# First version of a fused pre-LayerNorm graph-attention layer: five hand-synchronised engine programs, software-pipelined over 16 batches

A Trainium2 kernel in raw Bass, reviewed for correctness before it was run.

## The reference

~~~python
import numpy as np
import jax
import jax.numpy as jnp
def _softmax(x, axis=-1):
    return jax.nn.softmax(x, axis=axis)
def _gelu(x):
    return jax.nn.gelu(x, approximate=True)
def _silu(x):
    return jax.nn.silu(x)
def _sigmoid(x):
    return jax.nn.sigmoid(x)
def _layernorm(x, axis=-1, eps=1e-05):
    m = jnp.mean(x, axis=axis, keepdims=True)
    v = jnp.var(x, axis=axis, keepdims=True)
    return (x - m) / jnp.sqrt(v + eps)
def _scatter_add(tgt, idx, src, axis=0):
    return tgt.at[idx].add(src)
def _segment_sum(src, seg, n):
    return jax.ops.segment_sum(src, seg, n)
kernel_name = 'mk_adj_preln_d1_adj_r2_957e18'
def setup_inputs(seed: int=0):
    np.random.seed(seed)
    _w = jnp.asarray
    def _rec_inputs():
        import jax
        import jax.numpy as jnp
        _gk = jax.random.key(seed)
        x = -0.0002928 + 1 * jax.random.normal(jax.random.fold_in(_gk, 1), (16, 512, 256), jnp.float32)
        _a = jax.random.bernoulli(jax.random.fold_in(_gk, 2), 0.015625, (512, 512))
        _af = _a.astype(jnp.float32)
        adj = _af
        return (x, adj)
    x, adj = _rec_inputs()
    def _L0_gnn_setup():
        import jax, jax.numpy as jnp
        import numpy as np
        B, N, D, H = (4, 1024, 256, 8)
        HD = D // H
        key = jax.random.key(seed)
        ks = jax.random.split(key, 10)
        x = jax.random.normal(ks[0], (B, N, D), dtype=jnp.float32)
        adj = (jax.random.uniform(ks[1], (N, N)) < 0.1).astype(jnp.float32)
        s = 1.0 / np.sqrt(D)
        Wq = jax.random.normal(ks[2], (D, D), dtype=jnp.float32) * s
        Wk = jax.random.normal(ks[3], (D, D), dtype=jnp.float32) * s
        Wv = jax.random.normal(ks[4], (D, D), dtype=jnp.float32) * s
        Wo = jax.random.normal(ks[5], (D, D), dtype=jnp.float32) * s
        bq = jnp.zeros((D,), jnp.float32)
        bk = jnp.zeros((D,), jnp.float32)
        bv = jnp.zeros((D,), jnp.float32)
        bo = jnp.zeros((D,), jnp.float32)
        return {'x': x, 'adj': adj, 'Wq': Wq, 'bq': bq, 'Wk': Wk, 'bk': bk, 'Wv': Wv, 'bv': bv, 'Wo': Wo, 'bo': bo}
    _L0_gnn_all = _L0_gnn_setup()
    _L0_gnn_in = {k: v for k, v in _L0_gnn_all.items() if k in ('Wq', 'bq', 'Wk', 'bk', 'Wv', 'bv', 'Wo', 'bo')}
    del _L0_gnn_all
    return {'x': x, 'adj': adj, 'L0_gnn_Wq': _L0_gnn_in['Wq'], 'L0_gnn_bq': _L0_gnn_in['bq'], 'L0_gnn_Wk': _L0_gnn_in['Wk'], 'L0_gnn_bk': _L0_gnn_in['bk'], 'L0_gnn_Wv': _L0_gnn_in['Wv'], 'L0_gnn_bv': _L0_gnn_in['bv'], 'L0_gnn_Wo': _L0_gnn_in['Wo'], 'L0_gnn_bo': _L0_gnn_in['bo']}
def reference(x, adj, L0_gnn_Wq, L0_gnn_bq, L0_gnn_Wk, L0_gnn_bk, L0_gnn_Wv, L0_gnn_bv, L0_gnn_Wo, L0_gnn_bo):
    import jax
    import jax.numpy as jnp
    def _L0_gnn_ref(x, adj, Wq, bq, Wk, bk, Wv, bv, Wo, bo):
        import jax, jax.numpy as jnp
        import numpy as np
        B, N, D, H = (4, 1024, 256, 8)
        HD = D // H
        b, n, d = x.shape
        q = (x @ Wq + bq).reshape(b, n, H, HD)
        k = (x @ Wk + bk).reshape(b, n, H, HD)
        v = (x @ Wv + bv).reshape(b, n, H, HD)
        scores = jnp.einsum('bqhd,bkhd->bhqk', q, k) / jnp.sqrt(jnp.float32(HD))
        scores = scores + (1.0 - adj)[None, None, :, :] * -1000000000.0
        attn = jax.nn.softmax(scores, axis=-1)
        out = jnp.einsum('bhqk,bkhd->bqhd', attn, v).reshape(b, n, d)
        return out @ Wo + bo
    h = jnp.maximum(_layernorm(x, axis=-1), 0.0)
    x = x + _L0_gnn_ref(h, adj, L0_gnn_Wq, L0_gnn_bq, L0_gnn_Wk, L0_gnn_bk, L0_gnn_Wv, L0_gnn_bv, L0_gnn_Wo, L0_gnn_bo)
    return x
_drawn_inputs = setup_inputs
def setup_inputs(seed=0):
    import zlib
    import numpy as np
    out = dict(_drawn_inputs(seed))
    spreads = {'L0_gnn_bq': (0.0, 0.724),
     'L0_gnn_bk': (0.0, 0.8),
     'L0_gnn_bv': (0.0, 0.1),
     'L0_gnn_bo': (0.0, 0.1)}
    factors = {}
    for name, (base, spread) in spreads.items():
        noise = np.random.default_rng([zlib.crc32(name.encode()), seed]).standard_normal(out[name].shape)
        drawn = base * np.exp(spread * noise) if base else spread * noise
        out[name] = jnp.asarray(drawn.astype(out[name].dtype))
    for name, factor in factors.items():
        out[name] = (out[name] * factor).astype(out[name].dtype)
    return out
~~~

## The kernel

A first version; none has passed the check yet.

The kernel computes x + attention(relu(layernorm(x))) for 16 batches in one launch, with explicit semaphores and a 32-slot schedule per batch in which neighbouring batches overlap. The Q, K and V projections run as float32r matmuls on high/low splits. Q and K parts are stacked by DMA into a 128-row contraction, so one matmul per head and query tile gives the full product. Scores are kept negated so that one Vector instruction adds the mask and takes the row minimum. Probabilities are transposed on the tensor engine, and normalisation is applied after the value product through a spread of the reciprocal row sums.

~~~python
import math
from contextlib import ExitStack
import concourse.bass as bass
from concourse import mybir
HEADS = 8
MASKED = 1e9
EPS = 1e-5
def gnn_attention(nc, x, adj, Wq, bq, Wk, bk, Wv, bv, Wo, bo, out):
    fp32 = mybir.dt.float32
    fp32r = mybir.dt.float32r
    ALU = mybir.AluOpType
    ACT = mybir.ActivationFunctionType
    B, N, D = x.shape
    P = 128
    HD = D // HEADS
    TT = N // P
    DT = D // P
    G = P // HD
    UNITS = HEADS * TT
    GU = G * TT
    SCALE = 1.0 / math.sqrt(HD)
    LAG = 3
    SR = 4
    assert N == 512 and D == 256 and UNITS == 32 and GU == 16
    JOB_AT = {0: "cq1", 1: "ck1", 11: "ps1", 12: "cv0", 14: "cv1", 16: "nh0", 17: "nh1",
              21: "nq0", 22: "nk0", 24: "po0", 26: "po1", 28: "cs0"}
    JOBS = [j[1:] for j in JOB_AT.values()]
    BANK = {j: i % 2 for i, j in enumerate(JOBS)}
    OFFSET = {j[1:]: {"p": -1, "c": 0, "n": 1}[j[0]] for j in JOB_AT.values()}
    PV_AT = {4: (1, 0), 6: (1, 1), 8: (1, 2), 10: (1, 3), 20: (0, 0), 23: (0, 1), 25: (0, 2), 27: (0, 3)}
    x_tiles = x.rearrange("b (t p) d -> b p t d", p=P)
    out_tiles = out.rearrange("b (t p) d -> b p t d", p=P)
    ctx = ExitStack()
    with ctx:
        def sb(name, shape, dt=fp32):
            return ctx.enter_context(nc.sbuf_tensor(name, shape, dt))
        def sem(name):
            return ctx.enter_context(nc.semaphore(name))
        ident = sb("ident", [P, P])
        mask = sb("mask", [P, TT, N])
        w_raw = {w: sb(f"w{w}_raw", [P, DT, D]) for w in "qkvo"}
        w_hi = {w: sb(f"w{w}_hi", [P, DT, D], fp32r) for w in "qkv"}
        w_lo = {w: sb(f"w{w}_lo", [P, DT, D], fp32r) for w in "qkv"}
        b_col = {w: sb(f"b{w}_col", [P, DT]) for w in "qk"}
        bv_row = sb("bv_row", [P, D])
        bo_row = sb("bo_row", [P, D])
        x_in = sb("x_in", [P, TT, D])
        stats = sb("stats", [P, TT, 6])
        mean_var = sb("mean_var", [P, TT, 2])
        var_eps = sb("var_eps", [P, TT])
        minus_half = sb("minus_half", [P, TT])
        rs_guess = sb("rs_guess", [P, TT])
        rs_square = sb("rs_square", [P, TT])
        rs_error = sb("rs_error", [P, TT])
        rs_factor = sb("rs_factor", [P, TT])
        rstd = sb("rstd", [P, TT])
        normed = sb("normed", [P, TT, D])
        hT_hi = sb("hT_hi", [P, DT, N], fp32r)
        hT_lo = sb("hT_lo", [P, DT, N], fp32r)
        part_hi = {w: sb(f"{w}_hi", [P, N], fp32r) for w in "qk"}
        part_lo = {w: sb(f"{w}_lo", [P, N], fp32r) for w in "qk"}
        stack = {(w, g): sb(f"{w}_stack{g}", [P, G, N], fp32r) for w in "qk" for g in range(DT)}
        v_sb = sb("v_sb", [P, TT, D])
        scores = sb("scores", [P, SR, N])
        neg_max = sb("neg_max", [P, UNITS])
        probs = sb("probs", [P, SR, N])
        row_sum = sb("row_sum", [P, UNITS])
        row_inv = sb("row_inv", [P, UNITS])
        probsT = [sb(f"probsT{g}", [P, G, TT, N]) for g in range(DT)]
        inv_spread = [sb(f"inv_spread{g}", [P, N]) for g in range(DT)]
        attnT = [sb(f"attnT{g}", [P, N]) for g in range(DT)]
        x_res = sb("x_res", [P, TT, D])
        x_bias = sb("x_bias", [P, TT, D])
        y = sb("y", [P, TT, D])
        def bank(name):
            return ctx.enter_context(nc.psum_tensor(name, [P, N], fp32))
        ps_scores = [bank(f"ps_scores{i}") for i in range(2)]
        ps_turn = [bank(f"ps_turn{i}") for i in range(2)]
        ps_attn = [bank(f"ps_attn{g}") for g in range(DT)]
        ps_job = [bank(f"ps_job{i}") for i in range(2)]
        loaded = {n: sem(f"loaded_{n}") for n in ("adj", "w", "bias")}
        ident_ready = sem("ident_ready")
        consts_ready = sem("consts_ready")
        scaled_ready = sem("scaled_ready")
        split_hi_ready = sem("split_hi_ready")
        weights_ready = sem("weights_ready")
        x_loaded = sem("x_loaded")
        res_loaded = sem("res_loaded")
        stats_ready = sem("stats_ready")
        mean_var_ready = sem("mean_var_ready")
        rs_step = sem("rs_step")
        normed_ready = sem("normed_ready")
        res_ready = sem("res_ready")
        job_done = {j: sem(f"job_done_{j}") for j in JOBS}
        job_hi = {j: sem(f"job_hi_{j}") for j in JOBS if j[0] in "qkh"}
        job_taken = {j: sem(f"job_taken_{j}") for j in JOBS}
        stacked = {j: sem(f"stacked_{j}") for j in JOBS if j[0] in "qk"}
        scores_done = sem("scores_done")
        masked_ready = sem("masked_ready")
        probs_ready = sem("probs_ready")
        turned = sem("turned")
        turn_taken = [sem("turn_taken_dve"), sem("turn_taken_act")]
        inv_ready = [sem(f"inv_ready{g}") for g in range(DT)]
        attn_done = [sem(f"attn_done{g}") for g in range(DT)]
        attn_ready = [sem(f"attn_ready{g}") for g in range(DT)]
        stored = sem("stored")
        def job_before(b, j):
            at = (b - OFFSET[j]) * len(JOBS) + JOBS.index(j) - 2
            while at > -len(JOBS):
                before = JOBS[at % len(JOBS)]
                its = at // len(JOBS) + OFFSET[before]
                if 0 <= its < B:
                    return before, its
                at -= 2
            return j, -1
        def wait(eng, s, value):
            if not isinstance(value, int) or value > 0:
                eng.wait_ge(s, value)
        def whole(eng, body):
            body(-1, False, False, True)
            body(0, False, True, True)
            for b in range(1, B - 1):
                body(b, True, True, True)
            body(B - 1, True, True, False)
            body(B, True, False, False)
        block = ctx.enter_context(nc.Block())
        @block.sync
        def _(sp):
            sp.dma_start(x_in[:, :, :], x_tiles[0]).then_inc(x_loaded, 16)
            for w, src in zip("qkvo", (Wq, Wk, Wv, Wo)):
                sp.dma_start(w_raw[w][:, :, :], src.rearrange("(t p) n -> p t n", p=P)).then_inc(loaded["w"], 16)
            sp.dma_start(b_col["q"][:, :], bq.rearrange("(t p) -> p t", p=P),
                         allow_slow_non_contiguous=True).then_inc(loaded["bias"], 16)
            sp.dma_start(b_col["k"][:, :], bk.rearrange("(t p) -> p t", p=P),
                         allow_slow_non_contiguous=True).then_inc(loaded["bias"], 16)
            sp.dma_start(bv_row[:, :], bv.partition_broadcast(P)).then_inc(loaded["bias"], 16)
            sp.dma_start(bo_row[:, :], bo.partition_broadcast(P)).then_inc(loaded["bias"], 16)
            sp.dma_start(mask[:, :, :], adj.rearrange("(t p) k -> p t k", p=P)).then_inc(loaded["adj"], 16)
            def stack_up(job, b):
                w, g = job[0], int(job[1])
                wait(sp, scores_done, b * UNITS - (GU if g == 0 else 0))
                wait(sp, job_taken[job], b + 1)
                for r in range(G):
                    lo = r >= 2 if w == "q" else r % 2 == 1
                    src = (part_lo if lo else part_hi)[w]
                    for j in range(G):
                        sp.dma_start(stack[w, g][r * HD:(r + 1) * HD, j, :].bitcast(fp32),
                                     src[j * HD:(j + 1) * HD, :].bitcast(fp32)).then_inc(stacked[job], 16)
            def body(b, prev, cur, nxt):
                if nxt and cur:
                    wait(sp, normed_ready, (b + 1) * TT)
                    sp.dma_start(x_in[:, :, :], x_tiles[b + 1]).then_inc(x_loaded, 16)
                if prev:
                    wait(sp, res_ready, b - 1)
                    sp.dma_start(x_res[:, :, :], x_tiles[b - 1]).then_inc(res_loaded, 16)
                if cur:
                    stack_up("q1", b)
                    stack_up("k1", b)
                if nxt:
                    stack_up("q0", b + 1)
                    stack_up("k0", b + 1)
                if prev:
                    wait(sp, job_taken["o0"], b)
                    wait(sp, job_taken["o1"], b)
                    sp.dma_start(out_tiles[b - 1], y[:, :, :]).then_inc(stored, 16)
            whole(sp, body)
            sp.wait_ge(stored, 16 * B)
        @block.gpsimd
        def _(pool):
            pool.memset(ident[:, :], 0.0).then_inc(ident_ready, 1)
            pool.wait_ge(ident_ready, 1)
            pool.affine_select(out=ident[:, :], in_=ident[:, :], compare_op=ALU.not_equal, fill=1.0,
                               base=0, pattern=[[-1, P]], channel_multiplier=1).then_inc(ident_ready, 1)
            pool.memset(minus_half[:, :], -0.5).then_inc(consts_ready, 1)
            pool.wait_ge(consts_ready, 1)
            STEPS = 6
            def body(b, prev, cur, nxt):
                if nxt:
                    done = (b + 1) * STEPS
                    wait(pool, mean_var_ready, (b + 2) * TT)
                    pool.tensor_scalar(var_eps[:, :], mean_var[:, :, 1], EPS, None, ALU.add).then_inc(rs_step, 1)
                    wait(pool, rs_step, done + 1)
                    pool.tensor_tensor(rs_guess[:, :], var_eps[:, :], minus_half[:, :], ALU.pow).then_inc(rs_step, 1)
                    wait(pool, rs_step, done + 2)
                    pool.tensor_tensor(rs_square[:, :], rs_guess[:, :], rs_guess[:, :], ALU.mult).then_inc(rs_step, 1)
                    wait(pool, rs_step, done + 3)
                    pool.tensor_tensor(rs_error[:, :], rs_square[:, :], var_eps[:, :], ALU.mult).then_inc(rs_step, 1)
                    wait(pool, rs_step, done + 4)
                    pool.tensor_scalar(rs_factor[:, :], rs_error[:, :], -0.5, 1.5, ALU.mult, ALU.add).then_inc(rs_step, 1)
                    wait(pool, rs_step, done + 5)
                    pool.tensor_tensor(rstd[:, :], rs_guess[:, :], rs_factor[:, :], ALU.mult).then_inc(rs_step, 1)
                    wait(pool, rs_step, done + 6)
                    wait(pool, job_done["h1"], b + 1)
                    for t in range(TT):
                        pool.tensor_scalar(normed[:, t, :], x_in[:, t, :], mean_var[:, t, 0:1], rstd[:, t:t + 1],
                                           ALU.subtract, ALU.mult).then_inc(normed_ready, 1)
                if prev:
                    wait(pool, res_loaded, 16 * b)
                    wait(pool, job_taken["o1"], b - 1)
                    pool.wait_ge(loaded["bias"], 64)
                    pool.tensor_tensor(x_bias[:, :, :], x_res[:, :, :],
                                       bo_row[:, :].unsqueeze(1).to_broadcast([P, TT, D]), ALU.add).then_inc(res_ready, 1)
            whole(pool, body)
        @block.tensor
        def _(pe):
            pe.wait_ge(ident_ready, 2)
            pe.wait_ge(weights_ready, 3)
            def score(b, u):
                g, j, t = u // GU, u % GU // TT, u % TT
                if u % GU == 0:
                    wait(pe, stacked[f"q{g}"], (b + 1) * 16 * G * G)
                    wait(pe, stacked[f"k{g}"], (b + 1) * 16 * G * G)
                wait(pe, masked_ready, b * UNITS + u - 1)
                pe.matmul(ps_scores[u % 2][:, :], stack["q", g][:, j, t * P:(t + 1) * P], stack["k", g][:, j, :],
                          start=True, stop=True).then_inc(scores_done, 1)
            def turn(b, u):
                wait(pe, probs_ready, b * UNITS + u + 1)
                wait(pe, turn_taken[u % 2], b * UNITS // 2 + u // 2)
                for k in range(TT):
                    mm = pe.transpose(ps_turn[u % 2][:, k * P:(k + 1) * P], probs[:, u % SR, k * P:(k + 1) * P],
                                      ident[:, :])
                mm.then_inc(turned, 1)
            def attend(b, g, k):
                if k == 0:
                    for taken in turn_taken:
                        wait(pe, taken, b * UNITS // 2 + (g + 1) * GU // 2)
                    wait(pe, job_taken["v0"], b + 1)
                    wait(pe, job_taken["v1"], b + 1)
                    wait(pe, attn_ready[g], b)
                for j in range(G):
                    h = g * G + j
                    mm = pe.matmul(ps_attn[g][j * HD:(j + 1) * HD, :], v_sb[:, k, h * HD:(h + 1) * HD],
                                   probsT[g][:, j, k, :], start=(k == 0), stop=(k == TT - 1))
                if k == TT - 1:
                    mm.then_inc(attn_done[g], 1)
            def split_products(dst, pairs):
                todo = [(a, r) for (ah, al), (rh, rl) in pairs for a, r in ((ah, rh), (ah, rl), (al, rh))]
                for n, (a, r) in enumerate(todo):
                    mm = pe.matmul(dst, a, r, start=(n == 0), stop=(n == len(todo) - 1))
                return mm
            def job(b, j):
                kind, n = j[0], int(j[1])
                dst = ps_job[BANK[j]]
                before, its = job_before(b, j)
                wait(pe, job_taken[before], its + 1)
                if kind == "h":
                    wait(pe, normed_ready, (b + 1) * TT)
                    for t in range(TT):
                        mm = pe.transpose(dst[:, t * P:(t + 1) * P], normed[:, t, n * P:(n + 1) * P], ident[:, :])
                elif kind in "qk":
                    wait(pe, job_taken["h0"], b + 1)
                    wait(pe, job_taken["h1"], b + 1)
                    cols = slice(n * P, (n + 1) * P)
                    mm = split_products(dst[:, :], [((w_hi[kind][:, d, cols], w_lo[kind][:, d, cols]),
                                                     (hT_hi[:, d, :], hT_lo[:, d, :])) for d in range(DT)])
                elif kind == "v":
                    for i in range(2):
                        rows = slice((2 * n + i) * P, (2 * n + i + 1) * P)
                        mm = split_products(dst[:, i * D:(i + 1) * D],
                                            [((hT_hi[:, d, rows], hT_lo[:, d, rows]),
                                              (w_hi["v"][:, d, :], w_lo["v"][:, d, :])) for d in range(DT)])
                elif kind == "s":
                    wait(pe, inv_ready[n], b + 1)
                    for t in range(TT):
                        for i in range(G):
                            u = n * GU + i * TT + t
                            mm = pe.matmul(dst[i * HD:(i + 1) * HD, t * P:(t + 1) * P],
                                           row_inv[:, u:u + 1].to_broadcast([P, HD]), ident[:, :],
                                           start=True, stop=True)
                elif kind == "o":
                    for g in range(DT):
                        wait(pe, attn_ready[g], b + 1)
                    for i in range(2):
                        rows = slice((2 * n + i) * P, (2 * n + i + 1) * P)
                        for g in range(DT):
                            mm = pe.matmul(dst[:, i * D:(i + 1) * D], attnT[g][:, rows], w_raw["o"][:, g, :],
                                           start=(g == 0), stop=(g == DT - 1))
                mm.then_inc(job_done[j], 1)
            def body(b, prev, cur, nxt):
                there = {"p": prev, "c": cur, "n": nxt}
                for slot in range(UNITS):
                    if cur:
                        score(b, slot)
                    if slot < LAG and prev:
                        turn(b - 1, slot - LAG + UNITS)
                    if slot >= LAG and cur:
                        turn(b, slot - LAG)
                    if slot in PV_AT:
                        g, k = PV_AT[slot]
                        if prev and g == 1:
                            attend(b - 1, g, k)
                        if cur and g == 0:
                            attend(b, g, k)
                    if slot in JOB_AT and there[JOB_AT[slot][0]]:
                        j = JOB_AT[slot][1:]
                        job(b + OFFSET[j], j)
            whole(pe, body)
        @block.vector
        def _(dve):
            dve.wait_ge(loaded["w"], 64)
            dve.wait_ge(loaded["bias"], 64)
            dve.tensor_scalar(w_raw["q"][:, :, :], w_raw["q"][:, :, :], -SCALE, None, ALU.mult).then_inc(scaled_ready, 1)
            dve.tensor_scalar(b_col["q"][:, :], b_col["q"][:, :], -SCALE, None, ALU.mult).then_inc(scaled_ready, 1)
            dve.wait_ge(scaled_ready, 2)
            for n, w in enumerate("qkv"):
                dve.tensor_copy(w_hi[w][:, :, :], w_raw[w][:, :, :]).then_inc(split_hi_ready, 1)
                dve.wait_ge(split_hi_ready, n + 1)
                dve.tensor_tensor(w_lo[w][:, :, :], w_raw[w][:, :, :], w_hi[w][:, :, :].bitcast(fp32),
                                  ALU.subtract).then_inc(weights_ready, 1)
            dve.wait_ge(loaded["adj"], 16)
            dve.tensor_scalar(mask[:, :, :], mask[:, :, :], 1.0, -MASKED, ALU.subtract, ALU.mult).then_inc(scaled_ready, 1)
            dve.wait_ge(scaled_ready, 3)
            def masked(b, u):
                wait(dve, scores_done, b * UNITS + u + 1)
                wait(dve, probs_ready, b * UNITS + u - SR + 1)
                dve.tensor_tensor_reduce(scores[:, u % SR, :], ps_scores[u % 2][:, :], mask[:, u % TT, :], 1.0, 3e38,
                                         ALU.add, ALU.min, neg_max[:, u:u + 1]).then_inc(masked_ready, 1)
            def take_turned(b, u):
                g, j, t = u // GU, u % GU // TT, u % TT
                wait(dve, turned, b * UNITS + u + 1)
                if u % GU == 0:
                    wait(dve, attn_done[g], b)
                dve.tensor_copy(probsT[g][:, j, :, t * P:(t + 1) * P],
                                ps_turn[u % 2][:, :].rearrange("p (k q) -> p k q", q=P)).then_inc(turn_taken[0], 1)
            def low_part(b, j):
                w, g = j[0], int(j[1])
                wait(dve, job_hi[j], b + 1)
                dve.scalar_tensor_tensor(out=part_lo[w][:, :], in0=ps_job[BANK[j]][:, :], scalar=b_col[w][:, g:g + 1],
                                         in1=part_hi[w][:, :].bitcast(fp32), op0=ALU.add,
                                         op1=ALU.subtract).then_inc(job_taken[j], 1)
            def low_h(b, j):
                d = int(j[1])
                wait(dve, job_hi[j], b + 1)
                dve.scalar_tensor_tensor(out=hT_lo[:, d, :], in0=ps_job[BANK[j]][:, :], scalar=0.0,
                                         in1=hT_hi[:, d, :].bitcast(fp32), op0=ALU.max,
                                         op1=ALU.subtract).then_inc(job_taken[j], 1)
            def take_v(b, j):
                n = int(j[1])
                wait(dve, job_done[j], b + 1)
                wait(dve, attn_done[1], b)
                dve.tensor_tensor(v_sb[:, 2 * n:2 * n + 2, :], ps_job[BANK[j]][:, :].rearrange("p (t n) -> p t n", n=D),
                                  bv_row[:, :].unsqueeze(1).to_broadcast([P, 2, D]), ALU.add).then_inc(job_taken[j], 1)
            def invert(b, g):
                wait(dve, probs_ready, b * UNITS + (g + 1) * GU)
                wait(dve, job_done[f"s{g}"], b)
                dve.reciprocal(row_inv[:, g * GU:(g + 1) * GU], row_sum[:, g * GU:(g + 1) * GU]).then_inc(inv_ready[g], 1)
            def normalize(b, g):
                wait(dve, attn_done[g], b + 1)
                wait(dve, job_taken[f"s{g}"], b + 1)
                wait(dve, job_done["o1"], b)
                dve.tensor_tensor(attnT[g][:, :], ps_attn[g][:, :], inv_spread[g][:, :], ALU.mult).then_inc(attn_ready[g], 1)
            def take_out(b, j):
                n = int(j[1])
                wait(dve, job_done[j], b + 1)
                wait(dve, res_ready, b + 1)
                wait(dve, stored, b * 16)
                dve.tensor_tensor(y[:, 2 * n:2 * n + 2, :], ps_job[BANK[j]][:, :].rearrange("p (t n) -> p t n", n=D),
                                  x_bias[:, 2 * n:2 * n + 2, :], ALU.add).then_inc(job_taken[j], 1)
            def moments(b, t):
                if t == 0:
                    wait(dve, x_loaded, (b + 1) * 16)
                    wait(dve, normed_ready, b * TT)
                dve.bn_stats(stats[:, t, :], x_in[:, t, :]).then_inc(stats_ready, 1)
            def aggregate(b, t):
                wait(dve, stats_ready, b * TT + t + 1)
                dve.bn_aggr(mean_var[:, t, :], stats[:, t, :]).then_inc(mean_var_ready, 1)
            def body(b, prev, cur, nxt):
                for slot in range(UNITS):
                    if cur:
                        masked(b, slot)
                    u = (slot - LAG) % UNITS
                    if u % 2 == 0:
                        if slot < LAG and prev:
                            take_turned(b - 1, u)
                        if slot >= LAG and cur:
                            take_turned(b, u)
                    if slot == 2 and cur:
                        low_part(b, "q1")
                    if slot == 3 and cur:
                        low_part(b, "k1")
                    if slot == 4 and prev:
                        invert(b - 1, 1)
                    if 5 <= slot < 5 + TT and nxt:
                        moments(b + 1, slot - 5)
                    if 6 <= slot < 6 + TT and nxt:
                        aggregate(b + 1, slot - 6)
                    if slot == 13 and prev:
                        normalize(b - 1, 1)
                    if slot == 13 and cur:
                        take_v(b, "v0")
                    if slot == 15 and cur:
                        take_v(b, "v1")
                    if slot == 18 and nxt:
                        low_h(b + 1, "h0")
                    if slot == 19 and nxt:
                        low_h(b + 1, "h1")
                    if slot == 20 and cur:
                        invert(b, 0)
                    if slot == 23 and nxt:
                        low_part(b + 1, "q0")
                    if slot == 24 and nxt:
                        low_part(b + 1, "k0")
                    if slot == 25 and prev:
                        take_out(b - 1, "o0")
                    if slot == 27 and prev:
                        take_out(b - 1, "o1")
                    if slot == 30 and cur:
                        normalize(b, 0)
            whole(dve, body)
        @block.scalar
        def _(act):
            act.wait_ge(scaled_ready, 2)
            def exponential(b, u):
                wait(act, masked_ready, b * UNITS + u + 1)
                wait(act, turned, b * UNITS + u - SR + 1)
                if u % GU == 0:
                    wait(act, inv_ready[u // GU], b)
                act.activation(probs[:, u % SR, :], scores[:, u % SR, :], ACT.Exp, bias=neg_max[:, u:u + 1],
                               scale=-1.0, accum_out=row_sum[:, u:u + 1]).then_inc(probs_ready, 1)
            def take_turned(b, u):
                g, j, t = u // GU, u % GU // TT, u % TT
                wait(act, turned, b * UNITS + u + 1)
                if u % GU == 1:
                    wait(act, attn_done[g], b)
                act.activation(probsT[g][:, j, :, t * P:(t + 1) * P],
                               ps_turn[u % 2][:, :].rearrange("p (k q) -> p k q", q=P),
                               ACT.Copy).then_inc(turn_taken[1], 1)
            def high_part(b, j):
                w, g = j[0], int(j[1])
                wait(act, job_done[j], b + 1)
                wait(act, stacked[f"{w}{1 - g}"], (b + g) * 16 * G * G)
                act.activation(part_hi[w][:, :], ps_job[BANK[j]][:, :], ACT.Identity,
                               bias=b_col[w][:, g:g + 1]).then_inc(job_hi[j], 1)
            def high_h(b, j):
                d = int(j[1])
                wait(act, job_done[j], b + 1)
                wait(act, job_done["v1"], b)
                act.activation(hT_hi[:, d, :], ps_job[BANK[j]][:, :], ACT.Relu).then_inc(job_hi[j], 1)
            def take_spread(b, g):
                j = f"s{g}"
                wait(act, job_done[j], b + 1)
                wait(act, attn_ready[g], b)
                act.activation(inv_spread[g][:, :], ps_job[BANK[j]][:, :], ACT.Copy).then_inc(job_taken[j], 1)
            def body(b, prev, cur, nxt):
                for slot in range(UNITS):
                    if cur:
                        exponential(b, slot)
                    u = (slot - LAG) % UNITS
                    if u % 2 == 1:
                        if slot < LAG and prev:
                            take_turned(b - 1, u)
                        if slot >= LAG and cur:
                            take_turned(b, u)
                    if slot == 1 and cur:
                        high_part(b, "q1")
                    if slot == 2 and cur:
                        high_part(b, "k1")
                    if slot == 12 and prev:
                        take_spread(b - 1, 1)
                    if slot == 17 and nxt:
                        high_h(b + 1, "h0")
                    if slot == 18 and nxt:
                        high_h(b + 1, "h1")
                    if slot == 22 and nxt:
                        high_part(b + 1, "q0")
                    if slot == 23 and nxt:
                        high_part(b + 1, "k0")
                    if slot == 29 and cur:
                        take_spread(b, 0)
            whole(act, body)
_INS = ['x', 'adj', 'L0_gnn_Wq', 'L0_gnn_bq', 'L0_gnn_Wk', 'L0_gnn_bk', 'L0_gnn_Wv', 'L0_gnn_bv', 'L0_gnn_Wo',
        'L0_gnn_bo']
def kernel(**inputs):
    import numpy as _np
    import concourse.bacc as _bacc
    from concourse import mybir as _mybir
    from concourse.bass_utils import run_bass_kernel_spmd as _run
    nc = _bacc.Bacc("TRN2", target_bir_lowering=False, num_devices=1)
    arrays, args = {}, []
    for name in _INS:
        a = _np.ascontiguousarray(inputs[name])
        arrays[f"in_{name}_dram"] = a
        args.append(nc.dram_tensor(f"in_{name}_dram", a.shape, _mybir.dt.from_np(a.dtype), kind="ExternalInput").ap())
    args.append(nc.dram_tensor("out_0_dram", arrays["in_x_dram"].shape, _mybir.dt.float32, kind="ExternalOutput").ap())
    gnn_attention(nc, *args)
    r = _run(nc, [arrays], core_ids=[0])
    return r.results[0]["out_0_dram"]
~~~

## The check

The check is the build for the chip, then a run in the instruction-level simulator with its race detector on. The run must end, and the outputs must be finite and agree with the reference within bounds. The ways it can end:

A. it passes
B. a data race: two accesses to the same memory (SBUF, PSUM or DRAM) that nothing orders, a PSUM bank conflict among them
C. a semaphore race: a wait that different increments can meet, or an increment or clear that is not ordered with a wait and can change what the wait sees
D. deadlock or hang: instructions wait on each other for ever, whether the build finds the cycle, the simulator stops, or the run times out
E. NaN or inf turns up in an output or on the way
F. wrong values: finite, but they differ from the reference by more than the check allows
G. a read of memory that was never written or still holds another tile's data, or an access out of bounds
H. the build refuses the kernel: no space, an operand or instruction that the hardware rules do not allow, or a check of the builder such as low-precision accumulation
I. the chip stops the program with an error

## The review, before the run

**Space.** The SBUF tensors sum to 195,712 bytes per partition (`probsT` 65,536, `stack` 32,768), about 191.1 KiB, under the roughly 208 KiB usable. PSUM is 2+2+2+2 = 8 tensors of exactly one bank. There are 62 semaphores.

**Score ring.** `score` waits `masked_ready` for u-1, so unit u-2 has left the bank. `masked` waits `probs_ready` for u-3 and `exponential` waits `turned` for u-3. Both match SR = 4. `turn` waits `turn_taken[u % 2]` at 16b + u//2, the exact count of earlier units of that parity. Safe.

**`probsT`.** Vector writes even units and Scalar odd ones. The regions interleave but are disjoint in t. Each engine waits `attn_done[g]` at its first unit of the group (u % GU 0 and 1). `attend` waits for 8 or 16 takes of both parities. Safe if overlap is judged by element rather than by bounding box.

**Job banks.** Same-bank order is q1, s1, v1, h1, k0, o1 and k1, v0, h0, q0, o0, s0. `job_before` skips absent jobs: q1(0) finds k0(0), s1(15) finds o1(14), o0(15) finds s0(15). On q, k and h jobs Vector reads only after `job_hi`, so the two readers never share a bank unordered.

**`part_hi`/`part_lo`.** `high_part` waits `stacked[...]` at (b+g)*256. That gives q0(b) before q1(b), and q1(b-1) before q0(b). Vector inherits this through `job_hi`. Each job issues 16 DMAs of 16, and the tensor engine waits 256(b+1). `stack` reuse waits `scores_done` at 32b or 32b-16. Safe.

**Other reuse.**
- `hT` waits `job_done["v1"]`.
- `v_sb` waits `attn_done[1]`.
- `row_sum` waits `inv_ready`, and `row_inv` waits `job_done` of s.
- `inv_spread` waits `attn_ready`, and `attnT` waits `job_done["o1"]`.
- `x_in` waits `normed_ready`, `x_res` waits `res_ready`, `x_bias` waits `job_taken["o1"]`, and `y` waits `stored`.
- Same-engine read-after-write has its own waits (`rs_step`, `stats_ready`, `split_hi_ready`, `scaled_ready`).

**Semaphore races.** Each compute semaphore has one incrementing engine. DMA semaphores are waited at full totals, and the next round is issued only after the last one was consumed.

**Deadlock.** Every wait points to an earlier slot, or to the same slot in the order tensor, Vector, Scalar. For example, h0 at slot 16 needs `normed`, which needs moments at slots 5–8 and the load at the head of the SP body. SP reaches that load after `job_taken["o1"]`, from slot 27 of the previous body. Bodies -1, 0, 15 and 16 were traced through the flags. No cycle was found.

**Accumulation bits.** `attend` opens four groups in one bank, at partitions 0, 32, 64 and 96, each with its own `start=(k == 0)`. The PSUM page of the Trainium skill says a clear covers the bank only on the quadrants written, so the groups are independent. The v and o halves run one after the other in their bank. The s job writes all 128×512 elements before `take_spread` reads them.

**Numerics.** q rows [hi, hi, lo, lo] against k rows [hi, lo, hi, lo] give all four products. The projections drop only lo·lo. `scores` is -s + 1e9(1-adj), and exp(-scores + min) is 1 where `scores` is at its minimum, so row sums are at least 1. A row with no neighbour rounds to a constant 1e9, as in the reference. The power guess gets one Newton step.

**Least trust.** `stack` is float32r but is filled through `.bitcast(fp32)` on both sides of an SP DMA. The DMA page of the Trainium skill says a float32r destination always casts and needs the GpSimd queue, so the bitcast is necessary here. The sources are already rounded, so the values are right. A builder rule that inspects the dtype written by an operand's producer could still object. Next in doubt are `tensor_tensor_reduce` with positional arguments and a min seed of 3e38, `ALU.pow` on GpSimd, and outputs starting at partition 96.

Chances: A 0.63, B 0.08, C 0.02, D 0.03, E 0.02, F 0.05, G 0.01, H 0.15, I 0.01.

Forecast: A

## The result

The version passed the check.

## Why

The pass shows that the build accepts the kernel, the run ends, the race detector reports nothing and the outputs agree. The reasons below come from reading the code. No run with a wait removed is shown, so every slip described is not run.

**Score and turn banks.** `score` for unit u waits `masked_ready` at `b * UNITS + u - 1`. That is met once unit u-2, the last user of `ps_scores[u % 2]`, has been reduced. A value one lower would let the tensor engine write the bank while Vector may still read it. `turn` waits `turn_taken[u % 2]` at `b * UNITS // 2 + u // 2`, the number of earlier units of that parity. One semaphore per reader means neither engine's count can stand in for the other's.

**Shared job banks.** Twelve jobs alternate over two banks, and some are absent in the first and last bodies. `job_before` walks back in steps of two until it finds a job that exists. For q1 of batch 0 it passes over o1 of batch -2 and finds k0 of batch 0. For s1 of batch 15 it passes over q1 of batch 16 and finds o1 of batch 14. Waiting on the plain predecessor would ask s1 of batch 15 for a job that never runs, and it would wait for ever; for q1 of batch 0 the value would be -1, which the `wait` helper skips.

**One `part_hi`/`part_lo` pair for both groups.** `high_part` waits `stacked[f"{w}{1 - g}"]` at `(b + g) * 16 * G * G`. Each `stack_up` issues 16 DMAs of 16, so 256 is one full round. q1 of batch b waits for 256(b+1) on q0, and q0 of batch b for 256b on q1. Dropping the `+ g` would weaken q1's own wait by one round, yet q1 would still be ordered: `score` of unit 0, which the tensor engine issues before the q1 and k1 jobs, already waits for 256(b+1) on `stacked` of q0 and k0, and `job_done` carries that on. `score` of unit 16 in the body before does the same for q0 and k0, so these waits repeat an order that the tensor engine already gives. `low_part` inherits the order through `job_hi`.

**Long-lived buffers.** `high_h` waits `job_done["v1"]`, the last reader of `hT`. `take_v` waits `attn_done[1]`, after the last use of `v_sb`. `attend` waits for both parities before it reads `probsT`, and each copier waits `attn_done[g]` at its own first unit of a group.

**No cycle.** Laid out by slot, the waits of the job chain look back. For example q0 at slot 21 needs h0 and h1, which Vector takes at slots 18 and 19. o0 at slot 24 needs q0's bank, taken at slot 23. k1 at slot 1 needs s0's bank, taken by Scalar at slot 29 of the body before.

**Accumulation.** `attend` keeps four groups open in one bank, each on its own 32 partitions (`j * HD`). A `start` clears only the quadrants that matmul writes. On the chip, two open groups within one quadrant, each with its own `start`, would have lost partial sums. The v and o halves share all quadrants, but the first half finishes before the second starts.

**Values.** The scale is -1/sqrt(HD) on both `w_raw["q"]` and `b_col["q"]`, and the mask becomes +1e9(1-adj). The row minimum is therefore minus the row maximum, and `scale=-1.0` restores the sign. Scaling the weight alone would have left bq wrong, and bq is not zero here. Each row sum is at least 1, so `reciprocal` stays finite.

**Not settled.** The run does not show how much accuracy the high/low split adds, or whether fewer products would also meet the bounds. It does not show how near any value was to its bound. That float32r writes are rounded, so that the low part carries a remainder, is a reading of the code's intent that nothing shown measures.

## On a chip

A simulator pass does not show that silicon gives the same low-order bits for `ACT.Exp`, `ALU.pow` or the float32r products. For Exp, the Trainium skill's "ScalarE: Activation LUTs" reports errors of up to 165 ULP measured on the chip for inputs in [1, 2), a range that this kernel's Exp, with arguments of at most 0, does not use, and those errors are no comparison of the chip with the simulator; for `ALU.pow` and float32r nothing shown makes one. No chip run and no timing are shown.

## The review in hindsight

The forecast was right. A central step was to count each wait against its increments at the places where one buffer serves two users: "`high_part` waits `stacked[...]` at (b+g)*256", and the `job_before` results at both ends of the batch range. The review worked those lines out with numbers. A wrong predecessor for s1 of batch 15 would have been a hang, and so would a `stacked` value one round too high. A `stacked` value one round too low would not have raced, because `score` waits for the same totals before the tensor engine issues the job; the review did not notice that these waits are redundant.

The largest doubt, 0.15 on a build refusal, with float32r and the `.bitcast(fp32)` DMAs named first, is closed by the pass as far as the build and the simulator go. So are the doubts over `tensor_tensor_reduce`, `ALU.pow` and outputs at partition 96.

Two steps were thinner than their wording. "The sources are already rounded, so the values are right" is stated as fact, but no page or line above shows that rounding. "No cycle was found" gives one worked chain, where a slot table of the twelve jobs would have let a reader check the claim. Neither changed the outcome.

## What to carry to other kernels

In a hand-synchronised software pipeline, take each reused buffer and write down the last reader of the old contents on each compute engine that reads them, every DMA that reads them, and the exact semaphore values that prove these finished; then check those values again in the first and last trips, where some jobs do not exist. When several DMAs that nothing orders share one semaphore, wait only on the full total of a round, and let the next round start only once the engine that issues it is ordered after that total, by its own wait or, as here, through the consumer that waited for it. When several accumulation groups, each with its own `start`, are open in one PSUM bank, check that each keeps to its own 32-partition quadrants.
